# A change to a kernel

A Trainium2 kernel in raw Bass. Each change is traced through the code before it is run; then its result is given, and at the end why.

## The inputs

From the reference program:

~~~python
kernel_name = 'mk_gnn_resnorm_d4_gnn_r32_0a8a3d'
~~~

The reference program's inputs, by name, type and shape:

~~~text
x: float32 [3125, 256]
src: int32 [50000]
dst: int32 [50000]
edge_attr_10: float32 [50000, 10]
edge_attr_4: float32 [50000, 4]
L0_gnn_w_in: float32 [256, 256]
L0_gnn_b_in: float32 [256]
L0_gnn_ln1_g: float32 [2, 256]
L0_gnn_ln1_b: float32 [2, 256]
L0_gnn_ln2_g: float32 [2, 256]
L0_gnn_ln2_b: float32 [2, 256]
L0_gnn_wq: float32 [2, 256, 256]
L0_gnn_bq: float32 [2, 256]
L0_gnn_wk: float32 [2, 256, 256]
L0_gnn_bk: float32 [2, 256]
L0_gnn_wv: float32 [2, 256, 256]
L0_gnn_bv: float32 [2, 256]
L0_gnn_wo: float32 [2, 256, 256]
L0_gnn_bo: float32 [2, 256]
L0_gnn_w1: float32 [2, 256, 1024]
L0_gnn_b1: float32 [2, 1024]
L0_gnn_w2: float32 [2, 1024, 256]
L0_gnn_b2: float32 [2, 256]
L1_gnn_W: float32 [256, 64]
L1_gnn_Wl: float32 [4, 64]
L1_gnn_Wr: float32 [4, 64]
L1_gnn_b: float32 [64]
L2_gnn_W1: float32 [256, 256]
L2_gnn_b1: float32 [256]
L2_gnn_W2: float32 [256, 256]
L2_gnn_b2: float32 [256]
L2_gnn_a: float32 [1]
L3_gnn_w_00_0: float32 [64, 64]
L3_gnn_w_11_0: float32 [64, 64]
L3_gnn_w_01_1: float32 [64, 64]
L3_gnn_w_10_1: float32 [64, 64]
L3_gnn_fc_w1: float32 [10, 64]
L3_gnn_fc_w2: float32 [64, 1]
~~~

## The kernel

This version passes the check below. Parts that the changes do not touch are left out, as marked.

~~~python
import numpy as np
import concourse.bass as bass
from concourse import mybir
F = mybir.dt.float32
I = mybir.dt.int32
BF = mybir.dt.bfloat16
ALU = mybir.AluOpType
ACT = mybir.ActivationFunctionType
AX = mybir.AxisListType.X
NN = 3125
NE = 50000
W = 25
NP = W * 128
C = 391
T = 416
G = T // 4
SB = 26
L = SB * 128
NEG = -1e38
PADKEY = -100000.0
KS = 4
TAIL = NE - 127 * C
# ... lines 23 to 29 stand in the diff
        self.base, n = {}, 0
        for stage, k in steps.items():
            self.base[stage] = n
            n += k
    def __call__(self, stage, n):
        return self.sem, self.base[stage] + n
class Landed:
    def __init__(self, nc, name):
        self.sem = nc.alloc_semaphore(name)
    def __call__(self, n):
        return self.sem, 16 * n
class Ring:
    def __init__(self, nc, passes):
        places = max(passes.values())
        self.sems = [nc.alloc_semaphore(f"gathered{k}") for k in range(places)]
        self.places, self.base, n = dict(passes), {}, [0] * places
        for name, k in passes.items():
            self.base[name] = list(n)
            for s in range(k):
                n[s] += len(range(s, G, k))
    def sem(self, name, i):
        return self.sems[i % self.places[name]]
    def __call__(self, name, i):
        k = self.places[name]
        return self.sems[i % k], 64 * (self.base[name][i % k] + i // k + 1)
class Steps:
    def __init__(self, eng, sem):
        self.eng, self.sem, self.n = eng, sem, 0
    def mark(self, ins):
        ins.then_inc(self.sem, 1)
        self.n += 1
    def settle(self):
        self.eng.wait_ge(self.sem, self.n)
    def then(self, ins):
        self.mark(ins)
        self.settle()
def program(nc, a, out):
    V, S, P, GP, SY = nc.vector, nc.scalar, nc.tensor, nc.gpsimd, nc.sync
    def dram(name, shape, dt=F):
        return nc.dram_tensor(name, shape, dt, kind="Internal").ap()
    top = [0]
    arena = nc.alloc_sbuf_tensor("arena", [128, ARENA], F)
    def take(n):
        o = top[0]
        top[0] += (n + 7) // 8 * 8
        assert top[0] <= ARENA, top[0]
        return o
    def view(o, *dims):
        n = int(np.prod(dims))
        ap = arena[:, o:o + n]
        if len(dims) == 1:
            return ap
        names = "abcd"[:len(dims)]
        return ap.rearrange("p (%s) -> p %s" % (" ".join(names), " ".join(names)),
                            **{names[i]: dims[i] for i in range(len(dims))})
# ... lines 85 to 92 left out
    o_w = take(5640)
    o_ring = take(16 * 260)
    o_wv = take(2 * 4 * 272)
    o_oh = take(3 * 512)
# ... lines 97 to 101 left out
    def misc(*dims, dt=F):
        ap = view(mo[0], *dims)
        mo[0] += int(np.prod(dims))
        assert mo[0] <= o_misc + 4 * T + 1280
        return ap if dt == F else ap.bitcast(dt)
    wd_i, ws_i, isrc, idst = (misc(T, dt=I) for _ in range(4))
# ... lines 108 to 113 left out
    SC = view(o_S, T, 16)
    ACC = view(o_acc, W, 272)
    H = view(o_h, W, 256)
    WV = view(o_wv, 2, 4 * 272)
    WV4 = [WV[:, j, :].rearrange("p (k f) -> p k f", k=4) for j in range(2)]
    OH = view(o_oh, 3, 512)
    OHT = view(o_oht, 3, 256).bitcast(BF)
    OHB16 = view(o_oh, 3, 512)[:, :, 0:256].bitcast(BF)
    bank = [nc.alloc_psum_tensor(f"bank{i}", [128, 512], F) for i in range(8)]
# ... lines 123 to 125 left out
    assert o_acc + 2 * 9776 <= o_w
# ... lines 127 to 134 left out
    code = view(o_pb, 392)
    poss = view(o_pb + 400, C).bitcast(I)
# ... lines 137 to 147 left out
    fc1 = view(o_ring + 1100, 128)
    fc2 = view(o_ring + 1240, 2)
    emb = [view(o_pa + i * 1536, 1536) for i in range(2)]
    hid = [view(o_ring + i * 512, 512) for i in range(2)]
    zero = view(o_wv, 2176)
    CMP = view(o_acc, 25, C)
    wide = view(o_acc, T, 24)
# ... lines 155 to 175 stand in the diff
    WA = WM[:, 0:512].rearrange("p (k n) -> p k n", k=2)
    WB = WM[:, 512:1024].rearrange("p (k n) -> p k n", k=2)
# ... lines 178 to 186 stand in the diff
    D8 = view(o_S, SB, 16, 8)
    DS = view(o_S + L, L)
    SP8 = view(o_q, SB, 16, 8)
    SPs, FB, BB = view(o_acc, L), view(o_acc + L, L), view(o_q, L)
    rowA, rowAb, rowE, rowC = (view(o_sm + 256 + 128 * k, 128)[0:1] for k in range(4))
    ccol = view(o_sm + 770, 1)
    rowH = view(o_oh, 384)[0:1]
# ... lines 194 to 198 left out
    VB = view(o_q, 4, 256)
# ... lines 200 to 220 left out
    XT3 = view(o_ring, 2, 512)
# ... lines 222 to 225 left out
    M3 = view(o_S + 5120, 2, 4, 64)
    def blocked(x):
        return x.rearrange("p (b j) k -> p j b k", j=SB)
    tg1 = [dram(f"sa{k}", [R1, 8]) for k in range(KS)]
# ... lines 230 to 236 stand in the diff
    def flat(t, ncol):
        return t.rearrange("(p c) k -> p (c k)", c=ncol)
    def rows_bc(ap1, n):
        return ap1.rearrange("(o n) -> o n", o=1).to_broadcast([128, n])
    def kview(ap):
        return ap.rearrange("(k p) n -> p k n", p=128)
# ... lines 243 to 255 left out
    xx_clear = Signal(nc, "xx_clear", s_in=1, ffn1=1)
    bits = dict(s_in=W, qkv0=W, agg0=W, ffn0=W, qkv1=W, agg1=W, ffn1=W, l1=W, a0=W, a1=W, l3=W)
    ready = Signal(nc, "ready", **(bits | dict(s_in=0)))
    turned = Signal(nc, "turned", **bits)
    copied = Signal(nc, "copied", **bits)
    projected = Signal(nc, "projected", **(bits | dict(qkv0=3 * W, qkv1=3 * W)))
    taken = Signal(nc, "taken", **(bits | dict(qkv0=3 * W, qkv1=3 * W, l3=0)))
    q_scaled = Signal(nc, "q_scaled", qkv0=W, qkv1=W)
    self_made = Signal(nc, "self_made", qkv0=W, qkv1=W)
    q_split = Signal(nc, "q_split", qkv0=5, qkv1=5)
    scan_in = Signal(nc, "scan_in", flags=1, w0=1, w1=1)
    scan_turned = Signal(nc, "scan_turned", flags=7, w0=7, w1=7)
    scan_copied = Signal(nc, "scan_copied", flags=7, w0=7, w1=7)
    back_in = Signal(nc, "back_in", flags=1, w0=1, w1=1)
    back_turned = Signal(nc, "back_turned", flags=SB, w0=SB, w1=SB)
    back_read = Signal(nc, "back_read", flags=SB, w0=SB, w1=SB)
    index_made = Signal(nc, "index_made", prep=1, l1=1)
    exp_made = Signal(nc, "exp_made", w0=1, w1=1)
    acc_clear = Signal(nc, "acc_clear", v0=1, v1=1, l1=1, h0=1, h1=1, h2=1, h3=1, l3=1)
# ... lines 275 to 286 stand in the diff
    summed = Signal(nc, "summed", v0=T, v1=T, l1=T, h0=T, h1=T, h2=T, h3=T, l3=T)
    added = Signal(nc, "added", v0=T, v1=T, l1=T, h0=T, h1=T, h2=T, h3=T, l3=T)
    v_used = Signal(nc, "v_used", agg0=W, agg1=W)
    ff_mm = Signal(nc, "ff_mm", ffn0=56, ffn1=56)
    ff_gelu = Signal(nc, "ff_gelu", ffn0=56, ffn1=56)
# ... lines 292 to 300 left out
    mean_made = Signal(nc, "mean_made", h0=5, h2=5)
# ... lines 302 to 304 left out
    keys_in, fc_in, attr_in, zeros_out, sw_out = (
        Landed(nc, n) for n in ("keys_in", "fc_in", "attr_in", "zeros_out", "sw_out"))
    emb_in = [Landed(nc, f"emb_in{k}") for k in range(2)]
    xe_in, xx_in, w_landed = Landed(nc, "xe_in"), Landed(nc, "xx_in"), Landed(nc, "w_landed")
# ... lines 309 to 314 stand in the diff
    mt_out = [Landed(nc, f"mt_out{k}") for k in range(8)]
    y_out = [Landed(nc, f"y_out{k}") for k in range(4)]
    fin = Landed(nc, "fin")
    gen_in = Signal(nc, "gen_in", gen=7)
    gen_sums = Signal(nc, "gen_sums", gen=7)
    gen_used = Signal(nc, "gen_used", gen=7)
# ... lines 321 to 332 stand in the diff
    def sync_engine():
        SY.wait_ge(*edges_clear("prep", 3))
        for t_, nm in ((dsti, "dst"), (srci, "src")):
# ... lines 336 to 357 left out
        for k in range(KS):
            for h in range(2):
                SY.dma_start(flat(tg2[k], T)[:, h * 1664:(h + 1) * 1664], zero[:, 0:1664]).then_inc(zeros_out.sem, 16)
            SY.dma_start(flat(tg3[k], T), zero[:, 0:T * 2]).then_inc(zeros_out.sem, 16)
# ... lines 362 to 364 left out
        def load_w(ap, src):
            SY.dma_start(ap, src).then_inc(w_landed.sem, 16)
        def load_layer(l):
            load_w(wq, kview(a["L0_gnn_wq"][l]))
            load_w(wk, kview(a["L0_gnn_wk"][l]))
            load_w(wv, kview(a["L0_gnn_wv"][l]))
            load_w(bq, rows_bc(a["L0_gnn_bq"][l], 256))
            load_w(bk_, rows_bc(a["L0_gnn_bk"][l], 256))
            load_w(bv, rows_bc(a["L0_gnn_bv"][l], 256))
            load_w(wo, kview(a["L0_gnn_wo"][l]))
            load_w(bo, rows_bc(a["L0_gnn_bo"][l], 256))
            with nc.allow_non_contiguous_dma(reason="small columns"):
                load_w(gb[:, 0, :], col(a["L0_gnn_ln1_g"][l]))
                load_w(gb[:, 1, :], col(a["L0_gnn_ln1_b"][l]))
# ... lines 379 to 385 stand in the diff
        load_w(b_bc, rows_bc(a["L0_gnn_b_in"], 256))
        load_layer(0)
        SY.wait_ge(*order_made("prep", 3))
# ... lines 389 to 420 left out
        for l in LAYERS:
            if l == 1:
                SY.wait_ge(*taken("ffn0", W))
                load_layer(1)
# ... lines 425 to 439 stand in the diff
                SY.dma_start(XX1[0:NN - 3072, 24, :], a["x"][3072:NN, :]).then_inc(xx_in.sem, 16)
        SY.wait_ge(*ready("l1", 5))
        for k in range(KS):
            SY.wait_ge(*ordered[k](len(range(k, C, KS))))
        for k in range(KS):
            SY.dma_start(view(o_q + k * 2 * T, 2 * T), flat(tg3[k], T)).then_inc(t3_in.sem, 16)
        load_w(W1_, kview(a["L1_gnn_W"]))
        with nc.allow_non_contiguous_dma(reason="small transposed weights"):
            load_w(wlr[0:64, 0:4], a["L1_gnn_Wl"].rearrange("h o -> o h"))
            load_w(wlr[0:64, 4:8], a["L1_gnn_Wr"].rearrange("h o -> o h"))
        load_w(b_1, rows_bc(a["L1_gnn_b"], 64))
        for w in range(W):
            SY.wait_ge(*taken("l1", w + 1))
            SY.dma_start(X1T[w * 128:(w + 1) * 128, :], X1[:, w % 4, :]).then_inc(x1_out[w % 4].sem, 16)
        SY.wait_ge(*added("l1", T))
        load_w(WA, kview(a["L2_gnn_W1"]))
        load_w(WB, kview(a["L2_gnn_W2"]))
        load_w(b1_, rows_bc(a["L2_gnn_b1"], 256))
        load_w(b2_, rows_bc(a["L2_gnn_b2"], 256))
        for r in range(2):
            for w in range(W):
                SY.wait_ge(*taken(f"a{r}", w + 1))
# ... lines 462 to 467 left out
        load_w(W0[0:64, 0:64], a["L3_gnn_w_00_0"])
        load_w(W0[0:64, 64:128], a["L3_gnn_w_01_1"])
        load_w(W1c[0:64, 0:64], a["L3_gnn_w_10_1"])
        load_w(W1c[0:64, 64:128], a["L3_gnn_w_11_0"])
# ... lines 472 to 484 left out
    def pool_engine():
# ... lines 486 to 502 left out
        GP.iota(iota.bitcast(I), [[1, 128]], base=0, channel_multiplier=0).then_inc(consts_made.sem, 1)
        GP.iota(tstart.bitcast(I), [[128, T]], base=0, channel_multiplier=0).then_inc(consts_made.sem, 1)
        GP.iota(pcol.bitcast(I), [[0, 1]], base=0, channel_multiplier=1).then_inc(consts_made.sem, 1)
        def scatter(targets, source, index, cols, sems, done):
            for c in cols:
                k = c % KS
                before = done + len(range(k, c, KS))
                if before:
                    GP.wait_ge(*sems[k](before))
                GP.indirect_dma_start(
                    out=targets[k], out_offset=bass.IndirectOffsetOnAxis(ap=index[:, c:c + 1], axis=0),
                    in_=source(c), in_offset=None, bounds_check=targets[k].shape[0] - 1,
                    oob_is_err=False).then_inc(sems[k].sem, 16)
# ... lines 516 to 518 left out
        with GP.If_ne(unsorted, 0):
            GP.wait_ge(*gen_zeros(8))
            GP.wait_ge(*gen_place("gen", 1))
            scatter(tg1, lambda c: PW[:, c, 0:8], posi, range(C), gen_put, 0)
            GP.wait_ge(*zeros_out(12))
# ... lines 524 to 536 left out
        with GP.If_eq(in_order, 0):
            for i in range(G):
                GP.reg_load(rt, e0.bitcast(I)[0:1, 4 * i:4 * i + 4])
                for j in range(4):
                    if fetch_mine("pool", i, j):
                        first = GP.snap(rt[j], min_val=0, max_val=R2 - 128)
# ... lines 543 to 549 stand in the diff
                    out=ring[:, i % n, k, :], out_offset=None, in_=table,
                    in_offset=bass.IndirectOffsetOnAxis(ap=idx[:, 4 * i + k:4 * i + k + 1], axis=0)
# ... lines 552 to 571 stand in the diff
            GP.wait_ge(*x1_out[w](len(range(w, W, 4))))
        for i in range(G):
            if i >= 6:
                GP.wait_ge(*weighed("l1", i - 5))
            gather("l1", i, X1T, 72, idst, o_ring)
        for h in range(4):
# ... lines 578 to 582 left out
            for i in range(G):
                if i >= 4:
                    GP.wait_ge(*summed(name, 4 * (i - 4) + 4))
                gather(name, i, MT[h], 260, idst if h % 2 else isrc, o_ring)
# ... lines 587 to 589 left out
        for i in range(G):
            if i >= 3:
                GP.wait_ge(*weighed("l3", i - 2))
                GP.wait_ge(*weights_in("l3", i - 2))
            gather("l3", i, YT, 512, isrc, o_q)
    def vector_engine():
# ... lines 596 to 601 left out
        V.memset(srci, NP).then_inc(edges_clear.sem, 1)
        V.memset(dsti, NP).then_inc(edges_clear.sem, 1)
        V.memset(dstn, NP).then_inc(edges_clear.sem, 1)
# ... lines 605 to 608 left out
        d.mark(V.tensor_copy(iota, iota.bitcast(I)))
        d.mark(V.tensor_copy(tstart, tstart.bitcast(I)))
        d.mark(V.tensor_copy(pcol, pcol.bitcast(I)))
# ... lines 612 to 614 left out
        ask(V.tensor_reduce(viol, t1, AX, ALU.add))
        V.tensor_copy(flag, bank[7][:, 0:1]).then_inc(flag_made.sem, 1)
        d.mark(V.tensor_copy(PW[:, :, 0], srci))
        d.mark(V.tensor_copy(PW[:, :, 1], dsti))
        d.mark(V.memset(PW[:, :, 6:8], 1.0))
        d.then(V.tensor_scalar(t1i, srci, 127, 12, ALU.bitwise_and, ALU.logical_shift_left))
        d.mark(V.tensor_copy(code[:, 0:C], t1i))
        d.then(V.memset(code[:, C:392], 0.0))
        d.then(V.scalar_tensor_tensor(code[:, 0:C], PW[:, :, 1], 1.0, code[:, 0:C], ALU.add, ALU.add))
# ... lines 624 to 636 left out
        def buckets(nb, b0, dense_base, padded, give, used):
# ... lines 638 to 651 left out
            ins = V.tensor_tensor(off[:, 0:nb], base[:, 0:nb], bank[3][:, 0:nb], ALU.add)
# ... lines 653 to 701 left out
        padded_rows(poss).then_inc(order_made.sem, 1)
# ... lines 703 to 720 left out
        with V.If_ne(unsorted, 0):
# ... lines 722 to 730 left out
            def join(n, dst):
                parts = [view(o_acc + k * n, n) for k in range(KS)]
                d.mark(V.tensor_tensor(parts[0], parts[0], parts[1], ALU.add))
# ... lines 734 to 747 left out
        assert d.n == n_main
# ... lines 749 to 751 left out
        V.wait_ge(*w_landed(W_LOADS["layer0"]))
        for w in range(W):
            V.wait_ge(*projected("s_in", w + 1))
            V.tensor_tensor(H[:, w, :], bank[2 + w % 2][:, 0:256], b_bc, ALU.add).then_inc(taken.sem, 1)
        V.wait_ge(*taken("s_in", W))
        def ln_stats(name):
            for w in range(W):
                d.mark(V.bn_stats(ST[:, 6 * w:6 * w + 6], H[:, w, :]))
            d.settle()
            for w in range(W - 1):
                d.mark(V.bn_aggr(MS[:, 2 * w:2 * w + 2], ST[:, 6 * w:6 * w + 6]))
# ... lines 763 to 767 left out
        def load_and_project(l):
            name = f"qkv{l}"
            ln_stats(name)
            V.wait_ge(*w_landed(W_LOADS[f"layer{l}"]))
            V.wait_ge(*zeros_out(12))
            V.wait_ge(*sw_out(2))
            def norm(w):
                if w >= 2:
                    V.wait_ge(*turned(name, w - 1))
                normed(XN[:, w % 2, :], H[:, w, :], w).then_inc(ready.sem, 1)
            def split(w0, w1_):
                q_ = QWA[:, w0 % 10:w0 % 10 + 5, :]
                V.wait_ge(*self_made(name, w1_))
                d.then(V.tensor_copy(Q3[:, w0:w1_, 0, :], q_))
                d.then(V.tensor_tensor(q_, q_, Q3[:, w0:w1_, 0, :], ALU.subtract))
                d.then(V.tensor_copy(Q3[:, w0:w1_, 1, :], q_))
# ... lines 784 to 790 stand in the diff
                    V.wait_ge(*projected(name, 3 * w + k + 1))
                    V.tensor_tensor(o[:, k * 256:(k + 1) * 256], bank[2 + (3 * w + k) % 6][:, 0:256], bb,
                                    ALU.add).then_inc(taken.sem, 1)
                V.wait_ge(*q_scaled(name, w + 1))
                V.wait_ge(*taken(name, 3 * w + 3))
                d.then(V.tensor_tensor(o[:, 0:256], QWA[:, w % 10, 0:256], o[:, 256:512], ALU.mult))
                V.tensor_reduce(QWA[:, w % 10, 256:264], o[:, 0:256].rearrange("p (h d) -> p h d", d=32), AX,
# ... lines 798 to 814 left out
        ok = view(o_oh, T)
# ... lines 816 to 821 left out
        V.tensor_copy(isrc, PA[:, :, 0]).then_inc(index_made.sem, 1)
# ... lines 823 to 829 left out
        d.mark(V.tensor_tensor(B[:, 1:L], DS[:, 1:L], DS[:, 0:L - 1], ALU.not_equal))
# ... lines 831 to 834 left out
        d.mark(V.tensor_reduce(anyf, B[:, 0:L], AX, ALU.min))
        V.tensor_reduce(anyb, B[:, 1:L + 1], AX, ALU.min).then_inc(back_in.sem, 1)
# ... lines 837 to 844 left out
        d.mark(V.tensor_copy(rowA, bank[4][0:1, 0:128]))
# ... lines 846 to 851 left out
        def add_to_windows(name, i, width, wi, banks):
            ws = windows_of(V, regs, wi, i)
            for k in range(4):
                V.wait_ge(*summed(name, 4 * i + k + 1))
                if 4 * i + k:
                    V.wait_ge(*added(name, 4 * i + k))
                dst = ACC[:, bass.ds(ws[k], 1), 0:width]
                V.tensor_tensor(dst, dst, bank[banks[k]][:, 0:width].unsqueeze(1), ALU.add).then_inc(added.sem, 1)
# ... lines 860 to 887 left out
        for l in LAYERS:
# ... lines 889 to 894 left out
                make_onehot(name, i, OHB16[:, i % 3, :], locd)
            if l == 1:
                V.wait_ge(*summed("v0", T))
# ... lines 898 to 917 stand in the diff
            segment_max()
            V.tensor_tensor(FB, FB, BB, ALU.max).then_inc(back_in.sem, 1)
            for j in range(SB):
                V.wait_ge(*back_turned(wn, j + 1))
                s_ = SC.rearrange("p (b j) k -> p j b k", j=SB)[:, j]
                pv = bank[j % 4][:, 0:128].rearrange("p (b h) -> p b h", h=8)
                d.mark(V.tensor_tensor(s_[:, :, 0:8], s_[:, :, 0:8], pv, ALU.subtract))
                V.tensor_tensor(s_[:, :, 8:16], s_[:, :, 8:16], pv, ALU.subtract).then_inc(back_read.sem, 1)
            V.wait_ge(*exp_made(wn, 1))
            d.mark(V.tensor_tensor(SC[:, :, 8:16], SC[:, :, 8:16], FL.unsqueeze(2).to_broadcast([128, T, 8]), ALU.mult))
            d.settle()
# ... lines 929 to 931 left out
                if i >= 3:
                    V.wait_ge(*summed(name, 4 * (i - 3) + 4))
                make_onehot(name, i, OH[:, i % 3, :], locd)
# ... lines 935 to 944 stand in the diff
                                    ALU.mult).then_inc(weighed.sem, 1)
                if it >= 1:
                    add_to_windows(name, it - 1, 272, wd_i, [4 * ((it - 1) % 2) + k for k in range(4)])
                if it + 1 < G:
                    v_onehot(it + 1)
            V.wait_ge(*added(name, T))
            name = f"agg{l}"
# ... lines 952 to 955 left out
            d.then(V.tensor_tensor(H, H, bo.unsqueeze(1).to_broadcast([128, W, 256]), ALU.add))
            def aggregate(w):
                V.wait_ge(*v_in[w % 4](l * len(range(w % 4, W, 4)) + w // 4 + 1))
                if w >= 2:
                    V.wait_ge(*turned(name, w - 1))
                ag = XN[:, w % 2, :]
                V.tensor_tensor(ag.rearrange(hd, d=32), VB[:, w % 4, :].rearrange(hd, d=32),
# ... lines 963 to 968 left out
            for w in range(W + 1):
                if w + 1 < W:
                    aggregate(w + 1)
                if w >= 1:
                    u = w - 1
                    V.wait_ge(*projected(name, u + 1))
                    V.tensor_tensor(H[:, u, :], H[:, u, :], bank[2 + u % 2][:, 0:256], ALU.add).then_inc(taken.sem, 1)
            V.wait_ge(*taken(name, W))
# ... lines 977 to 980 left out
            def prepare(gr):
# ... lines 982 to 988 left out
                d.mark(V.tensor_tensor(H[:, gr * 4:gr * 4 + n_, :], H[:, gr * 4:gr * 4 + n_, :],
                                       b2.unsqueeze(1).to_broadcast([128, n_, 256]), ALU.add))
            prepare(0)
            for gr in range(7):
                d.settle()
                if gr < 6:
                    prepare(gr + 1)
                for w in range(gr * 4, min(gr * 4 + 4, W)):
                    V.wait_ge(*projected(name, w + 1))
                    V.tensor_tensor(H[:, w, :], H[:, w, :], bank[6 + w % 2][:, 0:256], ALU.add).then_inc(taken.sem, 1)
            d.settle()
            V.wait_ge(*taken(name, W))
        def norm_windows(name, part):
            ws_ = range(5 * part, 5 * part + 5)
            for w in ws_:
                d.mark(V.bn_stats(ST[:, 6 * w:6 * w + 6], H[:, w, :]))
            yield
            d.settle()
# ... lines 1007 to 1053 left out
        for w in range(W):
# ... lines 1055 to 1061 left out
            V.tensor_copy(EL[:, w, :], bank[4 + w % 2][:, 0:4]).then_inc(taken.sem, 1)
        V.wait_ge(*taken("l1", W))
        V.wait_ge(*w_landed(W_LOADS["l1"]))
# ... lines 1065 to 1079 left out
        for it in range(G + 4):
            i = it - 1
            if 0 <= i < G:
                rows = view(o_ring, 6, 4, 72)[:, i % 6]
                z = Z4[:, i % 3, :]
                z3 = z.rearrange("p (k h) -> p k h", h=4)
                V.wait_ge(*gathered("l1", i))
# ... lines 1087 to 1093 left out
            if 0 <= i < G:
                rows = view(o_ring, 6, 4, 72)[:, i % 6]
# ... lines 1096 to 1099 left out
                for k in range(4):
                    ins = V.tensor_tensor(WV4[i % 2][:, k, 0:256].rearrange("p (h d) -> p h d", h=4),
                                          rows[:, k, 0:64].unsqueeze(1).to_broadcast([128, 4, 64]),
                                          e[:, 4 * k:4 * k + 4].unsqueeze(2).to_broadcast([128, 4, 64]), ALU.mult)
                    if k == 3:
                        ins.then_inc(weighed.sem, 1)
# ... lines 1106 to 1110 left out
        V.wait_ge(*added("l1", T))
# ... lines 1112 to 1138 left out
        def hop(h):
# ... lines 1140 to 1151 left out
            V.wait_ge(*added(name, T))
# ... lines 1153 to 1172 left out
        V.wait_ge(*w_landed(W_LOADS["l2"]))
        for r in range(2):
# ... lines 1175 to 1184 left out
            else:
                V.wait_ge(*taken("a1", W))
# ... lines 1187 to 1204 left out
        V.wait_ge(*w_landed(W_LOADS["l3"]))
# ... lines 1206 to 1217 left out
        for it in range(G + 1):
            i = it
            if i < G:
# ... lines 1221 to 1223 left out
                V.wait_ge(*gathered("l3", i))
                if i >= 2:
                    V.wait_ge(*summed("l3", 4 * (i - 2) + 4))
                d.mark(V.tensor_tensor(M2[:, j].rearrange("p k (m o) -> p k m o", m=3), r_[:, :, 1:4, 1, :],
                                       cc[:, :, 1:4].unsqueeze(3).to_broadcast([128, 4, 3, 64]), ALU.mult))
                V.tensor_tensor(M1[:, j, 0:2].rearrange("p k (m o) -> p k m o", m=3),
                                r_[:, 0:2, 0, 1, :].unsqueeze(2).to_broadcast([128, 2, 3, 64]),
                                cc[:, 0:2, 1:4].unsqueeze(3).to_broadcast([128, 2, 3, 64]), ALU.mult).then_inc(weighed.sem, 1)
                d.settle()
                V.tensor_reduce(M3[:, j], M2[:, j].rearrange("p k (m o) -> p k o m", m=3), AX, ALU.add).then_inc(msg_red.sem, 1)
            if it >= 1:
                add_to_windows("l3", it - 1, 256, wd_i, [4 * ((it - 1) % 2) + k for k in range(4)])
            if it + 1 < G:
                l3_onehot(it + 1)
        V.wait_ge(*added("l3", T))
        for part in range(5):
            w0, w1_ = 5 * part, 5 * part + 5
            d.mark(V.tensor_tensor(H[:, w0:w1_, 0:64], H[:, w0:w1_, 0:64], ACC[:, w0:w1_, 0:64], ALU.add))
            hv = H[:, w0:w1_, 64:256].rearrange("p w (o m) -> p w o m", m=3)
            d.mark(V.tensor_tensor(hv, hv, ACC[:, w0:w1_, 64:256].rearrange("p w (m o) -> p w o m", m=3), ALU.add))
            d.settle()
            for _ in norm_windows("out", part):
                pass
    def scalar_engine():
# ... lines 1248 to 1253 left out
        def copy_turned(name, w, cols):
# ... lines 1255 to 1257 left out
            S.activation(XT[:, w % 2, 0:cols], bank[w % 2][:, 0:cols], ACT.Copy).then_inc(copied.sem, 1)
# ... lines 1259 to 1263 left out
        def roots(name, part, st_=None):
            S.wait_ge(*(st_ or stats)(name, part + 1))
            w0, w1_ = (0, W) if name[:3] in ("qkv", "ffn") else (5 * part, 5 * part + 5)
            S.activation(RS[:, w0:w1_], MS.rearrange("p (w k) -> p w k", k=2)[:, w0:w1_, 1], ACT.Sqrt,
                         bias=EP).then_inc(root.sem, 1)
        def load_and_project(l):
            name = f"qkv{l}"
            scale = float(1.0 / np.sqrt(32.0))
            roots(name, 0)
            S.wait_ge(*w_landed(W_LOADS[f"layer{l}"]))
            for w in range(W + 1):
                if w < W:
# ... lines 1276 to 1278 left out
                    for k in range(2):
                        ins = S.activation(XT[:, w % 2, k * 128:(k + 1) * 128], bank[w % 2][:, k * 128:(k + 1) * 128],
                                           ACT.Identity, scale=gb[:, 0, k:k + 1], bias=gb[:, 1, k:k + 1])
                    ins.then_inc(copied.sem, 1)
                if w >= 1:
                    u = w - 1
                    o = OUTB[:, u % 2, :]
                    S.wait_ge(*taken(name, 3 * u + 1))
                    if u // 5 >= 2:
                        S.wait_ge(*q_split(name, u // 5 - 1))
# ... lines 1289 to 1296 stand in the diff
                n = min(4, SB - q)
                S.wait_ge(*scan_turned(name, g + 1))
                S.activation(dst[:, q * 128:(q + n) * 128], bank[g % 4][:, 0:n * 128], ACT.Copy).then_inc(scan_copied.sem, 1)
# ... lines 1300 to 1307 left out
        S.wait_ge(*zeros_out(12))
# ... lines 1309 to 1311 left out
        for l in LAYERS:
# ... lines 1313 to 1316 left out
            for i in range(G):
                if i + 1 < G:
                    copy_onehot(name, i + 1)
                for k in range(4):
                    S.wait_ge(*qk(name, 4 * i + k + 1))
                    S.activation(SC[:, 4 * i + k, 8:16], bank[2 + (4 * i + k) % 6][:, 256:264],
                                 ACT.Copy).then_inc(self_edge.sem, 1)
            copy_scan(f"w{l}", SPs)
            S.wait_ge(*back_read(f"w{l}", SB))
            S.activation(SC, SC, ACT.Exp).then_inc(exp_made.sem, 1)
            name = f"v{l}"
            S.wait_ge(*acc_clear(name, 1))
            for i in range(G):
                if i >= 2:
                    S.wait_ge(*summed(name, 4 * (i - 2) + 4))
                S.activation(WV4[i % 2][:, :, 256:272], SC[:, 4 * i:4 * i + 4, :], ACT.Copy).then_inc(weights_in.sem, 1)
            for w in range(W):
                copy_turned(f"agg{l}", w, 256)
            name = f"ffn{l}"
            roots(name, 0)
            def copy_normed(gr):
                for w in range(gr * 4, min(gr * 4 + 4, W)):
                    S.wait_ge(*turned(name, w + 1))
                    for k in range(2):
                        ins = S.activation(XT4[:, gr % 2, k, (w % 4) * 128:(w % 4) * 128 + 128],
                                           bank[w % 2][:, k * 128:(k + 1) * 128], ACT.Identity,
                                           scale=gb[:, 2, k:k + 1], bias=gb[:, 3, k:k + 1])
                    ins.then_inc(copied.sem, 1)
            copy_normed(0)
            for gr in range(7):
                n = len(range(gr * 4, min(gr * 4 + 4, W))) * 128
                for j in range(8):
# ... lines 1349 to 1351 left out
                    S.activation(HT[:, j, 0:n], bank[2 + j % 4][:, 0:n], ACT.Gelu, bias=b1c[:, j:j + 1]).then_inc(ff_gelu.sem, 1)
# ... lines 1353 to 1372 left out
            steps("l1", 1, w)
# ... lines 1374 to 1376 left out
        for it in range(G + 4):
            if it + 1 < G:
                copy_onehot("l1", it + 1)
            i = it - 1
            if 0 <= i < G:
                S.wait_ge(*logit("l1", i + 1))
                if i >= 3:
                    S.wait_ge(*weighed("l1", i - 2))
                    S.wait_ge(*weights_in("l1", i - 2))
                S.activation(E4[:, i % 3, :], Z4[:, i % 3, :], ACT.Exp).then_inc(logit_exp.sem, 1)
            i = it - 2
            if 0 <= i < G:
# ... lines 1389 to 1391 left out
                S.activation(WV4[i % 2][:, :, 256:260], E4[:, i % 3, :].rearrange("p (k h) -> p k h", h=4),
# ... lines 1393 to 1404 left out
                steps("l3", 2, w)
# ... lines 1406 to 1416 left out
        for i in range(G):
# ... lines 1418 to 1420 left out
            S.wait_ge(*gathered("l3", i))
# ... lines 1422 to 1438 left out
    def table_copy(r, w):
# ... lines 1440 to 1443 left out
        S.activation(ST8[:, w % 8, 0:256], bank[2 + w % 2][:, 0:256], ACT.Copy).then_inc(taken.sem, 1)
    def tensor_engine():
# ... lines 1446 to 1500 left out
        P.wait_ge(*w_landed(W_LOADS["layer0"]))
        P.wait_ge(*xe_in(1))
        for w in range(W + 1):
# ... lines 1504 to 1509 left out
            if w >= 1:
                u = w - 1
                P.wait_ge(*copied("s_in", w))
                if u >= 2:
                    P.wait_ge(*taken("s_in", u - 1))
                proj(XT[:, u % 2, :], w_in, 256, bank[2 + u % 2]).then_inc(projected.sem, 1)
        def load_and_project(l):
            name = f"qkv{l}"
            P.wait_ge(*w_landed(W_LOADS[f"layer{l}"]))
            if l == 0:
                P.wait_ge(*taken("s_in", W))
            else:
                P.wait_ge(*taken("ffn0", W))
            for w in range(W + 1):
                if w >= 1:
                    u = w - 1
                    P.wait_ge(*copied(name, u + 1))
                    for k, wt in enumerate((wq, wk, wv)):
                        if 3 * u + k >= 6:
                            P.wait_ge(*taken(name, 3 * u + k - 5))
                        proj(XT[:, u % 2, :], wt, 256, bank[2 + (3 * u + k) % 6]).then_inc(projected.sem, 1)
# ... lines 1531 to 1569 left out
        def add_up(name, i, oh, rhs, banks):
            P.wait_ge(*onehot(name, i + 1))
            for k in range(4):
                if i >= 2:
                    P.wait_ge(*added(name, 4 * (i - 2) + k + 1))
# ... lines 1575 to 1577 left out
        for l in LAYERS:
# ... lines 1579 to 1581 left out
            P.wait_ge(*q_split(f"qkv{l}", 5))
# ... lines 1583 to 1607 left out
            for i in range(G):
                P.wait_ge(*weighed(name, i + 1))
# ... lines 1610 to 1612 left out
            P.wait_ge(*added(f"v{l}", T))
            for w in range(W + 1):
                if w >= 1:
                    u = w - 1
                    P.wait_ge(*copied(name, u + 1))
                    if u >= 2:
                        P.wait_ge(*taken(name, u - 1))
                    proj(XT[:, u % 2, :], wo, 256, bank[2 + u % 2]).then_inc(projected.sem, 1)
# ... lines 1621 to 1625 left out
            P.wait_ge(*taken(name, W))
            name = f"ffn{l}"
            P.wait_ge(*w_landed(W_LOADS[name]))
# ... lines 1629 to 1635 left out
            for gr in range(7):
# ... lines 1637 to 1648 left out
                for w in ws_:
                    if w >= 2:
                        P.wait_ge(*taken(name, w - 1))
# ... lines 1652 to 1656 left out
        P.wait_ge(*w_landed(W_LOADS["l1"]))
        P.wait_ge(*taken("ffn1", W))
        def x1_project(w):
# ... lines 1660 to 1662 left out
            if w >= 2:
                P.wait_ge(*taken("l1", w - 1))
# ... lines 1665 to 1681 left out
        for it in range(G + 4):
# ... lines 1683 to 1695 left out
            if 0 <= i < G:
                P.wait_ge(*weighed("l1", i + 1))
                P.wait_ge(*weights_in("l1", i + 1))
                for k in range(4):
                    if i >= 1:
                        P.wait_ge(*added("l1", 4 * (i - 1) + k + 1))
                    P.matmul(bank[4 + k][:, 0:260], OH8[:, i % 8, k * 128:(k + 1) * 128], WV4[i % 2][:, k, 0:260],
                             start=True, stop=True).then_inc(summed.sem, 1)
        P.wait_ge(*w_landed(W_LOADS["l2"]))
        P.wait_ge(*added("l1", T))
        for r in range(2):
            name = f"a{r}"
            for w in range(W + 1):
# ... lines 1709 to 1713 left out
                if w >= 1:
                    u = w - 1
                    P.wait_ge(*copied(name, u + 1))
                    if u >= 2:
                        P.wait_ge(*taken(name, u - 1))
                    proj(XT[:, u % 2, :], WB if r else WA, 256, bank[2 + u % 2]).then_inc(projected.sem, 1)
            P.wait_ge(*taken(name, W))
            for h in (2 * r, 2 * r + 1):
                P.wait_ge(*acc_clear(f"h{h}", 1))
                for i in range(G):
                    P.wait_ge(*gathered(f"h{h}", i))
                    add_up(f"h{h}", i, OH[:, i % 3, :], lambda k: view(o_ring, 4, 4, 260)[:, i % 4, k, 0:257],
                           [4 * (i % 2) + k for k in range(4)])
                P.wait_ge(*added(f"h{h}", T))
        P.wait_ge(*w_landed(W_LOADS["l3"]))
# ... lines 1729 to 1749 left out
        for i in range(G):
# ... lines 1751 to 1754 left out
            for k in range(4):
                b_ = bank[4 * j + k]
                if i >= 2:
                    P.wait_ge(*added("l3", 4 * (i - 2) + k + 1))
# ... lines 1759 to 1788 left out
~~~

## The check

Each version is built for the chip and then run in the instruction-level simulator with its race detector on. The run must end, and the outputs must be finite and agree with the reference within bounds. A version can fail by a data race, a semaphore race, a deadlock, NaN or inf, wrong values, a read of memory that it has not written, or a refusal by the build. The simulator fills memory that was never written with NaN and refuses most reads of bytes that still belong to an earlier tile.

## Change 1, to the kernel above

~~~diff
--- before.py
+++ after.py
@@ -23,7 +23,9 @@
 R1, R2 = 128 * C, 128 * T
 ARENA = 53200
 LAYERS = (0, 1)
-EDGE = {"k0": 4, "v0": 4, "k1": 4, "v1": 4, "l1": 6, "h0": 4, "h1": 4, "h2": 4, "h3": 4, "l3": 3}
+GATHERS = {"k0": 5, "k1": 5, "l1": 6, "h0": 4, "h1": 4, "h2": 4, "h3": 4, "l3": 3}
+VRING = 8
+EDGE = ("k0", "v0", "k1", "v1", "l1", "h0", "h1", "h2", "h3", "l3")
 class Signal:
     def __init__(self, nc, name, **steps):
         self.sem = nc.alloc_semaphore(name)
@@ -155,21 +157,25 @@
     dshift = view(o_sm + 960, 24)
     b128 = view(o_sm + 990, 25)
     e0 = view(o_oh + 1000, T)
-    XE = view(o_ring + 1536, 6, 256)
+    XE = view(o_w + 3360, 6, 256)
     XX = view(o_acc, W, 256)
     XX1 = view(o_S, W, 256)
-    w_in = view(o_ring + 3072, 2, 256)
-    b_bc = view(o_ring + 3584, 256)
+    w_in = view(o_ring + 3360, 2, 256)
+    b_bc = view(o_ring + 3872, 256)
     WM = view(o_w, 5640)
-    wq, wk, wv = (WM[:, 512 * k:512 * k + 512].rearrange("p (k n) -> p k n", k=2) for k in range(3))
-    bq, bk_, bv = (WM[:, 1536 + 256 * k:1792 + 256 * k] for k in range(3))
-    gb = WM[:, 2304:2312].rearrange("p (j k) -> p j k", k=2)
-    wo = WM[:, 2320:2832].rearrange("p (k n) -> p k n", k=2)
-    bo = WM[:, 2832:3088]
-    w1 = WM[:, 0:2048].rearrange("p (k n) -> p k n", k=2)
-    w2 = WM[:, 3328:5376].rearrange("p (k n) -> p k n", k=8)
-    b1c = WM[:, 3088:3096]
-    b2 = WM[:, 5376:5632]
+    gb = WM[:, 0:8].rearrange("p (j k) -> p j k", k=2)
+    b1c = WM[:, 8:16]
+    wo = WM[:, 16:528].rearrange("p (k n) -> p k n", k=2)
+    bo, b2 = WM[:, 528:784], WM[:, 784:1040]
+    o_big = o_w + 1056
+    KV = view(o_big, 5, 4, 512)
+    VR = view(o_big, VRING, 4, 256)
+    assert o_big + 5 * 2048 <= o_oh and o_big + VRING * 1024 <= o_wv
+    BIG = view(o_big, 6400)
+    wq, wk, wv = (BIG[:, 512 * k:512 * k + 512].rearrange("p (k n) -> p k n", k=2) for k in range(3))
+    bq, bk_, bv = (BIG[:, 1536 + 256 * k:1792 + 256 * k] for k in range(3))
+    w1 = BIG[:, 2304:4352].rearrange("p (k n) -> p k n", k=2)
+    w2 = BIG[:, 4352:6400].rearrange("p (k n) -> p k n", k=8)
     W1_ = WM[:, 0:128].rearrange("p (k n) -> p k n", k=2)
     wlr = WM[:, 128:136]
     b_1 = WM[:, 144:208]
@@ -178,9 +184,9 @@
     b1_, b2_ = WM[:, 1024:1280], WM[:, 1280:1536]
     W0 = WM[:, 0:128]
     W1c = WM[:, 128:256]
-    XN = view(o_ring, 2, 256)
-    XT = view(o_ring + 512, 2, 512)
-    OUTB = view(o_ring + 1536, 2, 768)
+    XN = view(o_ring + 1824, 2, 256)
+    XT = view(o_ring + 2336, 2, 512)
+    OUTB = view(o_ring, 2, 768)
     Q3 = view(o_q, W, 2, 132).bitcast(BF)
     QL = view(o_acc, W, 132).bitcast(BF)
     QWA = view(o_wv, 10, 264)
@@ -230,7 +236,8 @@
     tg2 = [dram(f"sb{k}", [R2, 8]) for k in range(KS)]
     tg3 = [dram(f"sc{k}", [R2, 2]) for k in range(KS)]
     SW = dram("SW", [R2, 8])
-    KT, VT = dram("KT", [NP, 256]), dram("VT", [NP, 256])
+    KVT = dram("KVT", [NP, 512])
+    VE = dram("VE", [G, 128, 4, 256])
     X1T = dram("X1T", [NP, 72])
     MT = [dram(f"MT{i}", [NP, 260]) for i in range(4)]
     YT = dram("YT", [NP, 512])
@@ -275,12 +282,13 @@
     stats = Signal(nc, "stats", qkv0=1, ffn0=1, qkv1=1, ffn1=1, l1=5, a0=5, l3=5)
     root = Signal(nc, "root", qkv0=1, ffn0=1, qkv1=1, ffn1=1, l1=5, a0=5, l3=5, out=5)
     stats_out = Signal(nc, "stats_out", out=5)
-    gathered = Ring(nc, EDGE)
+    gathered = Ring(nc, GATHERS)
     onehot = Signal(nc, "onehot", **{k: G for k in EDGE})
     onehot_mm = Signal(nc, "onehot_mm", k0=G, k1=G, l1=G)
     onehot_t = Signal(nc, "onehot_t", k0=G, k1=G, l1=G)
     q_edge = Signal(nc, "q_edge", k0=T, k1=T)
     qk = Signal(nc, "qk", k0=T, k1=T)
+    scored = Signal(nc, "scored", k0=G, k1=G)
     self_edge = Signal(nc, "self_edge", k0=T, k1=T)
     weighed = Signal(nc, "weighed", v0=G, v1=G, l1=G, l3=G)
     weights_in = Signal(nc, "weights_in", v0=G, v1=G, l1=G, l3=G)
@@ -309,6 +317,8 @@
     fetched = [Landed(nc, f"fetched{k}") for k in range(4)]
     tables_out = [Landed(nc, f"tables_out{k}") for k in range(2)]
     ordered = [Landed(nc, f"ordered{k}") for k in range(KS)]
+    v_kept = [Landed(nc, f"v_kept{k}") for k in range(5)]
+    v_read = [Landed(nc, f"v_read{k}") for k in range(VRING)]
     v_in = [Landed(nc, f"v_in{k}") for k in range(4)]
     t3_in = Landed(nc, "t3_in")
     x1_out = [Landed(nc, f"x1_out{k}") for k in range(4)]
@@ -321,12 +331,11 @@
     gen_place = Signal(nc, "gen_place", gen=2)
     gen_zeros, gen_back = Landed(nc, "gen_zeros"), Landed(nc, "gen_back")
     gen_put = [Landed(nc, f"gen_put{k}") for k in range(KS)]
-    W_LOADS = dict(layer0=17, ffn0=18, layer1=33, ffn1=34, l1=38, l2=42, l3=46)
+    W_LOADS = dict(layer0=16, ffn0=18, layer1=32, ffn1=34, l1=38, l2=42, l3=46)
     def fetch_mine(who, i, j):
         return (j < 2 or (j == 2 and i % 2 == 0)) if who == "sp" else (j == 3 or (j == 2 and i % 2))
     n_fetched = [sum(fetch_mine(w, i, j) for i in range(par, G, 2) for j in range(4))
                  for w in ("sp", "pool") for par in range(2)]
-    order_cols = (range(0, 240), range(240, C))
     def windows_of(eng, regs, wi, i):
         eng.reg_load(regs, wi[0:1, 4 * i:4 * i + 4])
         return [eng.snap(r, min_val=0, max_val=W - 1) for r in regs]
@@ -379,7 +388,6 @@
                 load_w(gb[:, 2, :], col(a["L0_gnn_ln2_g"][l]))
                 load_w(gb[:, 3, :], col(a["L0_gnn_ln2_b"][l]))
                 load_w(b1c, col(a["L0_gnn_b1"][l]))
-            load_w(w2, a["L0_gnn_w2"][l].rearrange("(k p) n -> p k n", p=128))
             load_w(b2, rows_bc(a["L0_gnn_b2"][l], 256))
         SY.dma_start(XE, a["x"][0:768, :].rearrange("(w p) f -> p w f", p=128)).then_inc(xe_in.sem, 16)
         load_w(w_in, kview(a["L0_gnn_w_in"]))
@@ -425,15 +433,26 @@
                 for w in range(W):
                     SY.wait_ge(*self_made("qkv1", w + 1))
                     o = OUTB[:, w % 2, :]
-                    SY.dma_start(KT[w * 128:(w + 1) * 128, :], o[:, 256:512]).then_inc(tables_out[w % 2].sem, 16)
-                    SY.dma_start(VT[w * 128:(w + 1) * 128, :], o[:, 512:768]).then_inc(tables_out[w % 2].sem, 16)
+                    SY.dma_start(KVT[w * 128:(w + 1) * 128, :], o[:, 256:768]).then_inc(tables_out[w % 2].sem, 16)
+            for i in range(G):
+                SY.wait_ge(*gathered(f"k{l}", i))
+                SY.dma_start(VE[i], KV[:, i % 5, :, 256:512]).then_inc(v_kept[i % 5].sem, 16)
+            SY.wait_ge(*scored(f"k{l}", G))
+            for k in range(5):
+                SY.wait_ge(*v_kept[k]((l + 1) * len(range(k, G, 5))))
+            for i in range(G):
+                if i >= VRING:
+                    SY.wait_ge(*weighed(f"v{l}", i - VRING + 1))
+                SY.dma_start(VR[:, i % VRING], VE[i]).then_inc(v_read[i % VRING].sem, 16)
             SY.wait_ge(*acc_clear(f"v{l}", 1))
             for w in range(W):
                 if w >= 4:
                     SY.wait_ge(*v_used(f"agg{l}", w - 3))
-                SY.dma_start(VB[:, w % 4, :], VT[w * 128:(w + 1) * 128, :]).then_inc(v_in[w % 4].sem, 16)
-            SY.wait_ge(*taken(f"agg{l}", W))
-            load_w(w1, kview(a["L0_gnn_w1"][l]))
+                SY.dma_start(VB[:, w % 4, :], KVT[w * 128:(w + 1) * 128, 256:512]).then_inc(v_in[w % 4].sem, 16)
+                if w == 3:
+                    SY.wait_ge(*added(f"v{l}", T))
+                    load_w(w1, kview(a["L0_gnn_w1"][l]))
+                    load_w(w2, a["L0_gnn_w2"][l].rearrange("(k p) n -> p k n", p=128))
             if l == 1:
                 SY.wait_ge(*xx_clear("ffn1", 1))
                 SY.dma_start(XX1[:, 0:24, :], a["x"][0:3072, :].rearrange("(w p) f -> p w f", p=128)).then_inc(xx_in.sem, 16)
@@ -543,7 +562,7 @@
                         GP.dma_start(PA[:, 4 * i + j, :], SW[bass.ds(first, 128), :]).then_inc(fetched[2 + i % 2].sem, 16)
         GP.end_ifs()
         def gather(name, i, table, width, idx, ring_o):
-            n = EDGE[name]
+            n = GATHERS[name]
             ring = view(ring_o, n, 4, width)
             for k in range(4):
                 GP.indirect_dma_start(
@@ -552,20 +571,18 @@
                 ).then_inc(gathered.sem(name, i), 16)
         GP.wait_ge(*index_made("prep", 1))
         for l in LAYERS:
-            k_, v_ = f"k{l}", f"v{l}"
+            k_ = f"k{l}"
             for par in range(2):
-                GP.wait_ge(*tables_out[par](2 * (l + 1) * len(range(par, W, 2))))
+                GP.wait_ge(*tables_out[par]((l + 1) * len(range(par, W, 2))))
+            GP.wait_ge(*q_split(f"qkv{l}", 5))
             for i in range(G):
-                if i >= 4:
-                    GP.wait_ge(*qk(k_, 4 * (i - 4) + 4))
-                gather(k_, i, KT, 256, isrc, o_ring)
-            GP.wait_ge(*qk(k_, T))
-            for i in range(G):
-                if i >= 4:
-                    GP.wait_ge(*weighed(v_, i - 3))
-                gather(v_, i, VT, 256, isrc, o_ring)
-            GP.wait_ge(*zeros_out(12))
-            scatter(tg3, lambda c: code[:, c:c + 2], poss, order_cols[l], ordered, 0)
+                if i >= 5:
+                    GP.wait_ge(*scored(k_, i - 4))
+                    GP.wait_ge(*v_kept[i % 5](l * len(range(i % 5, G, 5)) + i // 5))
+                gather(k_, i, KVT, 512, isrc, o_big)
+            if l == 0:
+                GP.wait_ge(*zeros_out(12))
+                scatter(tg3, lambda c: code[:, c:c + 2], poss, range(C), ordered, 0)
         GP.wait_ge(*index_made("l1", 1))
         GP.wait_ge(*acc_clear("l1", 1))
         for w in range(4):
@@ -784,7 +801,7 @@
                 V.tensor_tensor(QL[:, w0:w1_, :], q_, Q3[:, w0:w1_, 1, :], ALU.subtract).then_inc(q_split.sem, 1)
             def finish(w):
                 o = OUTB[:, w % 2, :]
-                before = 2 * (l * len(range(w % 2, W, 2)) + w // 2)
+                before = l * len(range(w % 2, W, 2)) + w // 2
                 if before:
                     V.wait_ge(*tables_out[w % 2](before))
                 for k, bb in enumerate((bq, bk_, bv)):
@@ -898,20 +915,19 @@
             for i in range(3):
                 k_onehot(i)
             for i in range(G):
-                rows = view(o_ring, 4, 4, 256)[:, i % 4]
-                tmp = WV4[i % 2]
+                rows = KV[:, i % 5, :, 0:256]
                 V.wait_ge(*gathered(name, i))
                 for k in range(4):
                     V.wait_ge(*q_edge(name, 4 * i + k + 1))
-                    V.tensor_tensor(tmp[:, k, 0:256], rows[:, k, :], bank[2 + (4 * i + k) % 6][:, 0:256],
+                    V.tensor_tensor(rows[:, k, :], rows[:, k, :], bank[2 + (4 * i + k) % 6][:, 0:256],
                                     ALU.mult).then_inc(qk.sem, 1)
                 V.wait_ge(*qk(name, 4 * i + 4))
-                d.mark(V.tensor_reduce(SC[:, 4 * i:4 * i + 4, 0:8],
-                                       tmp[:, :, 0:256].rearrange("p k (h d) -> p k h d", d=32), AX, ALU.add))
+                V.tensor_reduce(SC[:, 4 * i:4 * i + 4, 0:8], rows.rearrange("p k (h d) -> p k h d", d=32), AX,
+                                ALU.add).then_inc(scored.sem, 1)
                 if i + 3 < G:
                     k_onehot(i + 3)
             wn, name = f"w{l}", f"v{l}"
-            d.settle()
+            V.wait_ge(*scored(f"k{l}", G))
             V.wait_ge(*self_edge(f"k{l}", T))
             V.tensor_tensor(SP8, blocked(SC[:, :, 0:8]), blocked(SC[:, :, 8:16]), ALU.max).then_inc(scan_in.sem, 1)
             V.wait_ge(*scan_copied(wn, 7))
@@ -935,10 +951,10 @@
             v_onehot(0)
             for it in range(G + 1):
                 if it < G:
-                    V.wait_ge(*gathered(name, it))
+                    V.wait_ge(*v_read[it % VRING](l * len(range(it % VRING, G, VRING)) + it // VRING + 1))
                     if it >= 2:
                         V.wait_ge(*summed(name, 4 * (it - 2) + 4))
-                    rows = view(o_ring, 4, 4, 256)[:, it % 4]
+                    rows = VR[:, it % VRING]
                     V.tensor_tensor(WV4[it % 2][:, :, 0:256].rearrange("p k (h d) -> p k h d", d=32),
                                     rows.rearrange("p k (h d) -> p k h d", d=32),
                                     SC[:, 4 * it:4 * it + 4, 0:8].unsqueeze(3).to_broadcast([128, 4, 8, 32]),
@@ -1289,8 +1305,7 @@
                     S.activation(QWA[:, u % 10, 0:256], o[:, 0:256], ACT.Copy, scale=scale).then_inc(q_scaled.sem, 1)
                     if l == 0:
                         S.wait_ge(*self_made(name, u + 1))
-                        S.dma_start(KT[u * 128:(u + 1) * 128, :], o[:, 256:512]).then_inc(tables_out[u % 2].sem, 16)
-                        S.dma_start(VT[u * 128:(u + 1) * 128, :], o[:, 512:768]).then_inc(tables_out[u % 2].sem, 16)
+                        S.dma_start(KVT[u * 128:(u + 1) * 128, :], o[:, 256:768]).then_inc(tables_out[u % 2].sem, 16)
         def copy_scan(name, dst):
             for g in range(7):
                 q = 4 * g
~~~

### Trace

1. The diff in order:
- `EDGE` becomes a tuple; `GATHERS` drops v0/v1 and gives k0/k1 five places; `VRING = 8`.
- `XE`, `w_in`, `b_bc`, `XN`, `XT`, `OUTB` move. `KV`, `VR` and `BIG` start at `o_big`, and `wq..bv`, `w1`, `w2` live in `BIG`. `gb`, `b1c`, `wo`, `bo`, `b2` sit at the start of `WM`.
- DRAM: `KVT` replaces `KT`/`VT`, and `VE` is new.
- Semaphores: `scored`, `v_kept[5]` and `v_read[8]` are new. `W_LOADS` changes and `order_cols` goes.
- Sync: `w2` is loaded later, one KVT store per window, KV to VE stores, VE to VR loads, `w1`/`w2` loads inside the v_in loop.
- Pool: one gather stream per layer of width 512; the whole scatter runs in layer 0.
- Vector: `before` is halved, products are made in place in `KV`, `scored` is added, V rows come from `VR`.
- Scalar: one KVT store per window in layer 0.

2. Address map. The takes 5640, 4160 and 2176 are multiples of 8, so with w = `o_w`: `o_ring` = w+5640, `o_wv` = w+9800, `o_oh` = w+11976. `o_big` = w+1056. `KV` spans w+1056 to w+11296, under `o_oh`. `VR` ends at w+9248, under `o_wv`. Both asserts hold. `KV` does enter `o_wv`: slot 4 is w+9248 to w+11296.

3. Weights. `wq..bv` end at w+3360, `w1` is w+3360..5408, `w2` is w+5408..7456. `XE` is w+3360..4896, clear of the layer 0 loads. `XN` begins at w+7464, `XT` is w+7976..9000, `w_in` w+9000..9512, `b_bc` ends at w+9768. `w2` stays clear of `XN` and `XT`. It overlaps `OUTB`, but is loaded after `added(f"v{l}", T)`, by when `OUTB` is dead. Placement of `XT4` and `HT` is left out.

4. Load counts. `load_layer` issues 6 (q, k, v) + `wo`, `bo` + 4 `gb` + `b1c` + `b2` = 14. With `w_in` and `b_bc` this is 16. The two ffn loads give 18, layer 1 gives 32, then 34; l1 adds 4 to 38. All match `W_LOADS`.

5. KVT stores. One store per window means 13 for even and 12 for odd windows per layer. Pool waits `(l + 1) * len(range(par, W, 2))`, and `finish(2)` waits for 1 on `tables_out[0]`. These agree. The source `o[:, 256:768]` is K then V, and the column split in `KVT` matches `KV[..., 0:256]` and `[..., 256:512]`.

6. First gather into `KV`. Are old users of w+1056..11296 finished? Pool waits `q_split(..., 5)`, so all `self_made`, `taken`, and `projected` are done, and `QWA` has been read. `tables_out` covers the `OUTB` reads. The `zero` source was covered by Vector's `zeros_out(12)` and `sw_out(2)`. Closed.

7. Gather ring. At i=5 Pool waits `scored(k_, 1)` and `v_kept[0]` count 0+1. At i=52 it waits scored 48 and `v_kept[2]` count 10. At i=103 it waits scored 99 (item 98) and `v_kept[3]` count 20 (item 98). Slots are free on both halves, and each `gathered` semaphore has been waited on before its reuse. The in-place product touches columns 0:256 only, while the store reads 256:512, so these are disjoint. The last item in slot 4 is i=99, and no later gather reuses slot 4 in that layer. Pool therefore never waits for the store of item 99 in that layer.

8. VE to VR. Sync waits `scored(G)` and all five `v_kept` totals (21,21,21,21,20), then loads. At i=8 it waits `weighed(v, 1)`. Vector's count is `l*13 + it//8 + 1`, right as 104/8 = 13. Neither VR nor VE is read before it is written. `w1`/`w2` wait for `added(T)`, and V production never waits for v_in 4, so there is no cycle.

9. `WV` against `KV` slot 4. Who writes `o_wv` first in the v phase? Vector's product into `WV4[0][:, :, 0:256]` follows its wait on `v_read[0]`, which Sync issued after every `v_kept`. That writer closes. The second writer is Scalar: `S.wait_ge(*acc_clear(name, 1))`, then for i=0 and i=1, with no other wait, `S.activation(WV4[i % 2][:, :, 256:272], SC[...], ACT.Copy)`. For i=0, k=0 this writes w+10056..10072.

10. What still reads those words? Store item 99 reads `KV[:, 4, k, 256:512]`. For k=1 it starts at w+9248+512+256 = w+10016 and ends at w+10272. The range w+10056..10072 is inside it. For i=0, k=2 the write at w+10600..10616 lies within the k=2 half, w+10528..10784. For i=1, k=0 the write at w+11144..11160 lies within the k=3 half, w+11040..11296. The overlap is real in all 128 partitions.

11. Is there an order between store 99 and that write? The store's completion raises only `v_kept[4]` to 20. Its waiters are Pool, for i=5..103 (at most item 94 in slot 4), and Sync before the VR loads. From Sync the order travels only through `v_read` to Vector. Scalar's write depends on `acc_clear("v0")`. Vector's chain there is scored, scan, `back_read`, `exp_made` and the clear, all of them Vector, Tensor and Scalar work on gathered K halves. Vector's first `v_read` wait comes in the later `it` loop. The lines around the clear (929 to 931) are left out, but the diff leaves them unchanged, so they cannot name the new `v_kept` or `v_read`. From i=2 Scalar waits `summed`, which carries `weighed` and so `v_read`; only i=0 and i=1 are exposed.

12. Could queue order help? Stores 100..103 follow 99 on Sync, but the Trainium skill's DMA page says completion is not FIFO per issuing engine, and only the full semaphore count shows that data was moved. No engine on Scalar's path waits on those stores either. The write-after-read pair stays unordered.

13. Remaining places. `scatter` over all C in layer 0 needs `zeros_out(12)` and totals the `ordered` counts Sync later waits for. `VE` is rewritten in layer 1 only after layer 0's `v_read` fed `weighed`. `load_layer(1)` waits `taken("ffn0", W)`. `v_in` counts are unchanged. These close.

14. Weighing. Counts, space and the other buffer moves hold. One pair is open: the store of `KV` slot 4, item 99, into `VE[99]`, against Scalar's weight columns in `WV4[0]` and `WV4[1]`. The scan between them makes wrong data unlikely in time, yet no wait orders them, and a race detector should report it in layer 0. The forecast is a data race.

Verdict before the run: it fails with a data race (chance of passing: 21 in 100).

### Result

The version failed with a data race.

~~~text
RaceCondition: Single-core race (core 0)
WRITE(arena) without proper synchronization with prior op READ(arena) that updates v_kept4 to 320, but this WRITE only waited on v_kept4 >= 304. The prior op is SDMA packets on HWDGE queue of SP (qSPDynamicHW) engines 0,1,2,3,4,5,6,7,8,9,10,11,12,13,14,15 (#420 on engine 0).
Prior Instruction I-2290 :  SP DMACopy wait:S[gathered4]>=1280 out=[dt.float32@VE_set+12976128:[[256, 512], [1, 1], [1, 256]]] in=[dt.float32@arena_set+46400:[[53200, 128], [512, 4], [1, 256]]] queue=qSPDynamicHW mode=Copy oob_is_err=True cce_op=AluOpType.bypass single_packet=False ant_dge_precooked=False  update:S[v_kept4]+=16
Current Instruction I-76763 : ACT Activation wait:S[acc_clear]>=1 out=[dt.float32@arena_set+46952:[[53200, 128], [272, 4], [1, 16]]] in=[dt.float32@arena_set+10440:[[53200, 128], [1, 64]], 0, 1, 0] func=ActivationFunctionType.Copy  update:S[weights_in]++1
~~~

## Trying a fix

Steps 9 to 11 found this: I-2290 is store item 99, raising v_kept4 to 320, and I-76763 is Scalar's first weight copy at arena 46952, through the acc_clear wait alone. Scalar must wait for all the layer's slot 4 stores before that copy; only slot 4 reaches `o_wv`.

~~~diff
--- before.py
+++ after.py
@@ -1342,4 +1342,5 @@
             name = f"v{l}"
             S.wait_ge(*acc_clear(name, 1))
+            S.wait_ge(*v_kept[4]((l + 1) * len(range(4, G, 5))))
             for i in range(G):
                 if i >= 2:
~~~

The counts are 20 and 40 stores, so 320 and 640, and they cover both exposed copies. The stores need only gathers already fed by `scored`, so no cycle appears. Layer 1 raises `v_kept[4]` only after Sync has waited for layer 0's total, so the new wait is safe. The remaining risk is a second overlap, likely in the left-out placement of `XT4` and `HT` beside the longer `w2`; it weighs less than the closed pair. Chance of passing: 84 in 100.

The patched version passed the check.

The pass confirms that this wait closes the reported pair and that no deadlock follows; the patched version was not run on a chip. It cures the fault and gives up only the overlap of Scalar's first weight copies with the last slot 4 store. "The stores need only gathers already fed by `scored`" is incomplete: Pool's gathers also wait for `v_kept`, but only for earlier stores, so there is still no cycle. The risk named for `XT4` and `HT` was a guess at left-out lines; no fault showed there. Nor is `w2` longer: it holds 2048 columns before and after the change, which only moves it from w+3328..5376 to w+5408..7456.

## Why change 1 failed

Only the full semaphore count shows that a DMA is done, as the Trainium skill's DMA page states. Before the change, the K ring ended at `o_ring + 4096`, below `o_wv`, and `WV4` held only Vector's `tmp` in the K phase. A chip has the same missing order and could store weights into `VE[99]`; the long scan in between makes that unlikely (not run).

The trace in hindsight. Steps 10 and 11 decided it, and both hold. The result agrees that the left-out lines 929 to 931 supply no wait that covers the store of item 99: the writer was ordered only after `v_kept4 >= 304`, which Pool's wait for item 94 in slot 4 gives. Step 14's view that wrong data is "unlikely in time" is an estimate, not run. Step 3 leaves the placement of `XT4` and `HT` open; the patched version leaves them alone, and its run reports no fault there.

To carry over. When a ring is enlarged over another buffer and a new DMA reads its slots, list every engine that next writes those words and check that each one has a wait, its own or through a chain, covering the last DMA of every overlapping slot, not only the reuse waits inside the ring.
